# A change to a kernel

A Trainium2 kernel in raw Bass. Each change is traced through the code before it is run; then its result is given, and at the end why.

## The inputs

The reference program's inputs, by name, type and shape:

~~~text
L0_attn_x: float32 [2, 4096, 512]
L0_attn_Wq: float32 [512, 512]
L0_attn_Wk: float32 [512, 512]
L0_attn_Wv: float32 [512, 512]
L0_attn_Wa: float32 [512, 16]
L0_attn_ba: float32 [16]
L0_attn_Wb: float32 [512, 16]
L0_attn_bb: float32 [16]
L0_attn_Wg: float32 [512, 512]
L0_attn_Wo: float32 [512, 512]
L0_attn_g_norm: float32 [512]
L0_ffn_slot_init: float32 [64, 512]
L0_ffn_slot_scale: float32 [64, 1]
L0_ffn_w1: float32 [256, 1024]
L0_ffn_b1: float32 [256]
L0_ffn_w2: float32 [64, 256]
L0_ffn_b2: float32 [64]
L0_ffn_gru_wih: float32 [1536, 512]
L0_ffn_gru_whh: float32 [1536, 512]
L0_ffn_gru_bih: float32 [1536]
L0_ffn_gru_bhh: float32 [1536]
L0_ffn_wv: float32 [512, 512]
L0_ffn_bv: float32 [512]
L0_ffn_wo: float32 [512, 512]
L0_ffn_bo: float32 [512]
L0_ffn_tau: float32 [1]
~~~

## The kernel

This version passes the check below. Parts that the changes do not touch are left out, as marked.

~~~python
import numpy as np
import concourse.bass as bass
from concourse import mybir
from concourse.alu_op_type import AluOpType as ALU
from contextlib import ExitStack
f32 = mybir.dt.float32
i32 = mybir.dt.int32
ACT = mybir.ActivationFunctionType
AX = mybir.AxisListType
B, T, D = 2, 4096, 512
H, HD = 16, 32
NS, HID = 64, 256
P = 128
KC = D // P
NT = T // P
CH = 32
NC = P // CH
BIG = -3.0e38
def build(nc, x, Wq, Wk, Wv, Wa, ba, Wb, bb, Wg, Wo, g_norm, slot_init, slot_scale, w1, b1, w2, b2,
          wih, whh, bih, bhh, wv, bv, wo, bo, tau, out):
    ctx = ExitStack()
    with ctx:
        def sb(name, cols, dt=f32):
            return ctx.enter_context(nc.sbuf_tensor(name, [P, cols], dt))
        def sem(name):
            return ctx.enter_context(nc.semaphore(name))
        def sem2(name):
            return [sem(f"{name}{b}") for b in range(B)]
        x2_dram = nc.dram_tensor("x2_scratch", (B, NT, P, D), f32, kind="Internal").ap()
        at_dram = [nc.dram_tensor(f"alphaT_scratch{m}", (NT, P, P), f32, kind="Internal").ap() for m in range(2)]
        n_dram = nc.dram_tensor("n_scratch", (B, H, P, CH), f32, kind="Internal").ap()
        y_dram = nc.dram_tensor("y_scratch", (B, H, P, CH), f32, kind="Internal").ap()
        wih_dram = nc.dram_tensor("wihT_scratch", (P, 12 * D), f32, kind="Internal").ap()
        vo_dram = nc.dram_tensor("voT_scratch", (P, KC * D), f32, kind="Internal").ap()
# ... lines 35 to 47 left out
        before = sb("before", P)
        upto = sb("upto", P)
        after = sb("after", P)
# ... lines 51 to 71 left out
        scr = [sb(f"scr{b}", D) for b in range(B)]
# ... lines 73 to 79 left out
        kqT = [sb(f"kqT{b}", 2 * D) for b in range(B)]
        qg = [sb(f"qg{b}", 2 * D) for b in range(B)]
        qa = [sb(f"qa{b}", 2 * D) for b in range(B)]
        nn = [sb(f"nn{b}", D) for b in range(B)]
        pk = [sb(f"pk{b}", 2 * D) for b in range(B)]
# ... lines 85 to 88 left out
        sm = [sb(f"sm{b}", 352) for b in range(B)]
        def heads(t, n=1):
            return t[:, 0:n * D].rearrange("p (h e) -> p h e", h=H)
        def bc(col):
            return col.unsqueeze(2).to_broadcast([P, H, HD])
        def allheads(mask):
            return mask.unsqueeze(1).to_broadcast([P, H, HD])
        SMALL = {}
# ... lines 97 to 104 left out
        def s(b, name):
            o, n = SMALL[name]
            return sm[b][:, o:o + n]
        voT = bd[0]
        D33 = [dm[b][:, :].rearrange("p (h e) -> p h e", h=H) for b in range(B)]
        hT = [kn[b][:, 0:2 * P] for b in range(B)]
        rx = [xn, qs]
        AB = [ctx.enter_context(nc.psum_tensor(f"AB{b}", [P, 1024], f32)) for b in range(B)]
        C = [ctx.enter_context(nc.psum_tensor(f"C{b}", [P, 512], f32)) for b in range(B)]
        ST = [ctx.enter_context(nc.psum_tensor(f"ST{b}", [P, 512], f32)) for b in range(B)]
        A = [AB[b][:, 0:512] for b in range(B)]
# ... lines 116 to 121 left out
        dve_own, pool_own, act_own = sem("dve_own"), sem("pool_own"), sem("act_own")
        xin_in, at_in, x2_st, at_st = sem2("xin_in"), sem("at_in"), sem2("x2_st"), sem("at_st")
        each = ("ffn_ps x1 bn xn xT_ps xnT k_ps v_ps ab_ps q_ps g_ps ssk kn v_ev qsq ssq q_ev "
                "zi gate e4 dec_ps draw d33 gram_ps s_ps scp y_ps yq "
                "y3 yT_ps yT x2 rbn rrs rxn rxT_ps rxnT h_ps hT lg_ps top ex al").split()
        shared = ("uw qg wo_ps ksq rs rk rq ez ln la be tanh rhsd cum_ps kd kqt kp qaT yv yrs ysq nn gq_ps "
                  "uw_ps kbd y1_ps xhold ghold rqh").split()
        S = {n: sem2(n) for n in each}
        S.update({n: [sem(n)] * B for n in shared})
        def both(i, b):
            return 2 * i - 1 + b
        sl_ps, sacc, aT_ps, aT = sem("sl_ps"), sem("sacc"), sem("aT_ps"), sem("aT")
        n_out, n_in, y_out, y_in = sem("n_out"), sem("n_in"), sem("y_out"), sem("y_in")
# ... lines 135 to 137 left out
        block = ctx.enter_context(nc.Block())
        def stand_alone(e):
            e.sem_inc(carriers, 1)
        class Own:
            def __init__(self, e, sm_):
                self.e, self.sem, self.base, self.n = e, sm_, 0, 0
            def __call__(self, ins):
                ins.then_inc(self.sem, 1)
                self.n += 1
                self.e.wait_ge(self.sem, self.base + self.n)
# ... lines 148 to 158 left out
        NJ = len(jobs)
        HSJ = [j for j in range(NJ) if jobs[j][3][0] == "hs"][0]
# ... lines 161 to 166 left out
        def wihT_at(k, j):
            n = 3 * k + j
            for buf, cols in wih_region:
                if n < cols:
                    return buf[:, n * D:(n + 1) * D]
                n -= cols
        def woT_at(k):
            return (vk[0], vk[1])[k // 2][:, (k % 2) * D:(k % 2 + 1) * D]
        def dest(j):
            kind, r = jobs[j][3]
            if kind == "w1":
                return w1T[:, :].rearrange("p (k n) -> p k n", k=KC)[:, :, r * P:(r + 1) * P]
            if kind == "w2":
                return w2T[:, :].rearrange("p (k n) -> p k n", k=2)
            if kind == "hs":
                return hsT[:, :].rearrange("p (k n) -> p k n", k=KC)
            if kind == "whh":
                return whh_ring[r % 2][:, :].rearrange("p (k n) -> p k n", k=KC)
            return None
        LD = 16 * 20
# ... lines 187 to 194 left out
        def ring_user(j, n):
            seen = 0
            for jj in range(NJ):
                if jobs[jj][0] is not None:
                    if seen == n - 4:
                        return jj + 1
                    seen += 1
        def ring_no(j):
            return sum(1 for jj in range(j) if jobs[jj][0] is not None)
        def diagonal(b, c):
            return bd[b][CH * c:CH * (c + 1), :].rearrange("p (h m) -> p h m", h=H)[:, :, CH * c:CH * (c + 1)]
        def gh_part(pe, mm, r, j):
            pe.wait_ge(wt_ev, HSJ + 2 + r)
            if r >= 2:
                pe.wait_ge(gh_ev, r - 1)
            for k in range(KC):
                last = mm(C[r % 2][:, 0:P], hsT[:, k * P:(k + 1) * P], whh_ring[r % 2][:, k * P:(k + 1) * P],
                          start=(k == 0), stop=(k == KC - 1))
            last.then_inc(gh_ps, 1)
        giT, gr, gz, gn, ht, hTT = kn[0], qs[0], qs[1], gate[0], gate[1], kn[1]
        NMID = 4
# ... lines 216 to 256 left out
            def load(dst, src):
                sp.dma_start(dst, src, allow_slow_non_contiguous=True).then_inc(ld, 16)
# ... lines 259 to 295 left out
            def load_x(src, n, i, free):
                for b in range(B):
                    if free is not None:
                        sp.wait_ge(free[b], i)
                    sp.dma_start(xin[b][:, :], src[b, bass.ds(n, 1), :, :].rearrange("o p d -> (o p) d"))\
                        .then_inc(xin_in[b], 16)
            def store_at(m, n, count):
                sp.wait_ge(aT, count)
                sp.dma_start(at_dram[m][bass.ds(n, 1), :, :].rearrange("o p d -> (o p) d"), aT_out[:, :])\
                    .then_inc(at_st, 16)
# ... lines 306 to 325 left out
            def load_at(m, n):
                sp.dma_start(aT_in[:, :], at_dram[m][bass.ds(n, 1), :, :].rearrange("o p d -> (o p) d"))\
                    .then_inc(at_in, 16)
            def prefetch(m):
                load_x(x_t, m, m, S["x1"])
                load_at(0, m)
# ... lines 332 to 385 left out
        def _(pe):
# ... lines 387 to 419 left out
            def transpose_to(dst, src):
                for k in range(KC):
                    last = tr(dst[:, k * P:(k + 1) * P], src[:, k * P:(k + 1) * P], ident[:, :])
                return last
            def route_xT(j, n, dst, src):
                for b in range(B):
                    pe.wait_ge(S["rxn"][b], n)
                    if j is not None:
                        pe.wait_ge(S["yT"][b], j)
                    transpose_to(dst[b], src[b]).then_inc(S["rxT_ps"][b], 1)
            def route_hidden(j, n, dst):
                for b in range(B):
                    pe.wait_ge(S["rxnT"][b], n)
                    if j is not None:
                        pe.wait_ge(S["x2"][b], j)
                    for j2 in range(2):
                        for k in range(KC):
                            last = mm(dst[b][:, j2 * P:(j2 + 1) * P], w1T[:, k * HID + j2 * P:k * HID + (j2 + 1) * P],
                                      xnT[b][:, k * P:(k + 1) * P], start=(k == 0), stop=(k == KC - 1))
                    last.then_inc(S["h_ps"][b], 1)
            def route_logits(j, n):
                for b in range(B):
                    if j is None and b == 0:
                        pe.wait_ge(aT, n - 1)
                    pe.wait_ge(S["hT"][b], n)
                    for j2 in range(2):
                        last = mm(Bk[b][:, HID:HID + NS], hT[b][:, j2 * P:(j2 + 1) * P], w2T[:, j2 * NS:(j2 + 1) * NS],
                                  start=(j2 == 0), stop=(j2 == 1))
                    last.then_inc(S["lg_ps"][b], 1)
            def route_slots(j, n, src):
                if j is None:
                    pe.wait_ge(sacc, n - 1)
                for b in range(B):
                    pe.wait_ge(S["al"][b], n)
                    al = alpha[:, b * NS:(b + 1) * NS]
                    mm(A[0][b * NS:(b + 1) * NS, :], al, src[b][:, :], start=True, stop=True)
                    last = mm(A[1][b * NS:(b + 1) * NS, 0:1], al, ones[:, 0:1], start=True, stop=True)
                last.then_inc(sl_ps, 1)
                tr(Bk[0][:, 3 * P:4 * P], alpha[:, :], ident[:, :]).then_inc(aT_ps, 1)
            def pass1_pe(n, odd, more):
                route_logits(None, n)
                if more:
                    route_xT(None, n + 1, C, rx[1 - odd])
                    route_hidden(None, n + 1, ST)
                route_slots(None, n, rx[odd])
# ... lines 465 to 472 left out
            mid(pe, 0)
            def h32(t, c, h, w, o, n):
                return t[CH * c:CH * (c + 1), h * w + o:h * w + o + n]
            def blocks(b, rhs):
                for h in range(H):
                    last = mm(AB[b][:, h * 2 * HD:(h + 1) * 2 * HD], bd[b][:, h * P:(h + 1) * P],
                              rhs[:, h * 2 * HD:(h + 1) * 2 * HD], start=True, stop=True)
                return last
            def project(b, m, dst):
                for k in range(KC):
                    last = mm(dst, xnT[b][:, k * P:(k + 1) * P], w_kvqg[:, (k * 4 + m) * D:(k * 4 + m + 1) * D],
                              start=(k == 0), stop=(k == KC - 1))
                return last
            def first_ffn(m, free, count):
                for b in range(B):
                    if free is not None:
                        pe.wait_ge(S[free][b], count)
                    pe.wait_ge(at_in, 16 * m)
                    mm(C[b][:, :], aT_in[b * NS:(b + 1) * NS, :], sv[b * NS:(b + 1) * NS, :], start=True, stop=True)\
                        .then_inc(S["ffn_ps"][b], 1)
            def first_xT(m):
                for b in range(B):
                    pe.wait_ge(S["xn"][b], m)
                    transpose_to(C[b], xn[b]).then_inc(S["xT_ps"][b], 1)
            def first_k(m):
                for b in range(B):
                    pe.wait_ge(S["xnT"][b], m)
                    project(b, 0, C[b][:, :]).then_inc(S["k_ps"][b], 1)
            def step_pe(n, j, m):
                if n is not None:
                    if j is not None:
                        pe.wait_ge(sacc, j + NT - 1)
                    for b in range(B):
                        for k in range(KC):
                            last = mm(A[b][:, 0:2 * H], xnT[b][:, k * P:(k + 1) * P], w_ab[:, k * 2 * H:(k + 1) * 2 * H],
                                      start=(k == 0), stop=(k == KC - 1))
                        last.then_inc(S["ab_ps"][b], 1)
                    for b in range(B):
                        pe.wait_ge(S["kn"][b], n)
                        project(b, 2, C[b][:, :]).then_inc(S["q_ps"][b], 1)
                if j is not None:
                    pe.wait_ge(aT, j + NT - 1)
                    pe.wait_ge(y_in, 16 * B * NC * j)
                    for b in range(B):
                        pe.wait_ge(S["kp"][b], both(j, b))
                        if n is not None:
                            pe.wait_ge(S["zi"][b], n)
                        else:
                            pe.wait_ge(sacc, j + NT - 1)
                        blocks(b, vk[b]).then_inc(S["uw_ps"][b], 1)
                if n is not None:
                    for b in range(B):
                        pe.wait_ge(S["q_ev"][b], n)
                        project(b, 1, C[b][:, :]).then_inc(S["v_ps"][b], 1)
                if j is not None:
                    for b in range(B):
                        pe.wait_ge(S["uw"][b], both(j, b))
                        pe.wait_ge(S["kd"][b], both(j, b))
                        blocks(b, pk[b]).then_inc(S["gq_ps"][b], 1)
                        pe.wait_ge(S["scp"][b], NC * (j - 1) + 1)
                        stand_alone(pe)
                        for c in range(NC):
                            o = CH * ((c + 1) % NC)
                            for h in range(H):
                                mm(ST[b][o:o + CH, h * HD:(h + 1) * HD], h32(pk[b], c, h, 2 * HD, HD, HD),
                                   h32(u[b], c, h, HD, 0, HD), start=(h == 0), stop=False, skip_group_check=True)
                if n is not None:
                    for b in range(B):
                        pe.wait_ge(S["la"][b], both(n, b))
                        if j is not None:
                            pe.wait_ge(S["qg"][b], both(j, b))
                        for m2, mask in enumerate((before, upto, after, chunk)):
                            last = mm(A[b][:, m2 * H:(m2 + 1) * H], mask[:, :], s(b, "la"), start=True, stop=True)
                        last.then_inc(S["cum_ps"][b], 1)
                        pe.wait_ge(S["v_ev"][b], n)
                        project(b, 3, C[b][:, :]).then_inc(S["g_ps"][b], 1)
                    for b in range(B):
                        pe.wait_ge(S["rhsd"][b], both(n, b))
                        mm(Bk[b][:, :], after[:, :], dr[b][:, :], start=True, stop=True).then_inc(S["dec_ps"][b], 1)
                if j is not None:
                    for b in range(B):
                        if n is not None:
                            pe.wait_ge(S["gate"][b], n)
                        stand_alone(pe)
                        for h in range(H):
                            for c in range(NC):
                                last = mm(h32(C[b], c, h, HD, 0, HD), h32(pk[b], c, h, 2 * HD, 0, CH),
                                          h32(u[b], c, h, HD, 0, HD), start=(h == 0), stop=False, skip_group_check=True)
                        last.then_inc(S["y1_ps"][b], 1)
                if n is not None:
                    for b in range(B):
                        pe.wait_ge(S["kqt"][b], both(n, b))
                        pe.wait_ge(S["kbd"][b], both(n, b))
                        pe.wait_ge(S["e4"][b], n)
                        pe.wait_ge(S["draw"][b], n)
                        blocks(b, kqT[b]).then_inc(S["gram_ps"][b], 1)
                if j is not None:
                    for c in range(NC):
                        for b in range(B):
                            if c == 0:
                                pe.wait_ge(S["qg"][b], both(j, b))
                            pe.wait_ge(S["scp"][b], NC * (j - 1) + c + 1)
                            stand_alone(pe)
                            o = CH * ((c + 1) % NC)
# ... lines 577 to 584 left out
                                last.then_inc(S["y_ps"][b], 1)
                if m is not None:
                    first_ffn(m, "gate" if j is None else "yq", n if j is None else j)
                if j is not None:
                    for b in range(B):
                        if n is not None:
                            pe.wait_ge(S["nn"][b], both(n, b))
                        pe.wait_ge(S["y3"][b], j)
                        transpose_to(A[b], qs[b]).then_inc(S["yT_ps"][b], 1)
                    for b in range(B):
                        pe.wait_ge(S["yT"][b], j)
                        for k in range(KC):
                            last = mm(Bk[b][:, :], xnT[b][:, k * P:(k + 1) * P], w_out[:, k * D:(k + 1) * D],
# ... lines 598 to 624 left out
        def _(sc):
            act = nc.scalar.activation
            own = Own(sc, act_own)
            for j in range(0, NJ):
# ... lines 629 to 638 left out
                else:
                    act(dest(j), view, ACT.Copy).then_inc(wt_ev, 1)
            def move(dst, src, n, ps, done):
                sc.wait_ge(ps, n)
                act(dst, src, ACT.Copy).then_inc(done, 1)
            def route_move_x(n, src):
                for b in range(B):
                    move(xnT[b][:, :], src[b][:, :], n, S["rxT_ps"][b], S["rxnT"][b])
            def route_gelu(n, src):
                for b in range(B):
                    sc.wait_ge(S["h_ps"][b], n)
                    for j in range(2):
                        last = act(hT[b][:, j * P:(j + 1) * P], src[b][:, j * P:(j + 1) * P], ACT.Gelu, bias=h_bias[:, j:j + 1])
                    last.then_inc(S["hT"][b], 1)
            def route_exp(n):
                for b in range(B):
                    sc.wait_ge(S["top"][b], n)
                    act(lgt[b][:, 2 * NS:3 * NS], lgt[b][:, 0:NS], ACT.Exp, bias=s(b, "negm")).then_inc(S["ex"][b], 1)
            def route_aT(n):
                sc.wait_ge(aT_ps, n)
                sc.wait_ge(at_st, 16 * (n - 1))
                act(aT_out[:, :], Bk[0][:, 3 * P:4 * P], ACT.Copy).then_inc(aT, 1)
            sc.wait_ge(ready, 1)
            route_move_x(1, C)
# ... lines 663 to 671 left out
            def move_first(m):
                for b in range(B):
                    move(xnT[b][:, :], C[b][:, :], m, S["xT_ps"][b], S["xnT"][b])
            def square_k(m):
                for b in range(B):
                    sc.wait_ge(S["k_ps"][b], m)
                    act(scr[b][:, :], C[b][:, :], ACT.Square).then_inc(S["ksq"][b], 1)
            def move_state(j, b, c):
                sc.wait_ge(S["s_ps"][b], NC * (j - 1) + c)
                act(ss[b][CH * c:CH * (c + 1), :], ST[b][CH * c:CH * (c + 1), :], ACT.Copy).then_inc(S["scp"][b], 1)
            def step_act(n, j, m):
                if j is not None:
                    for b in range(B):
                        move_state(j, b, 0)
                if n is not None:
                    for b in range(B):
                        sc.wait_ge(S["zi"][b], n)
                        act(s(b, "ez"), s(b, "zi"), ACT.Exp).then_inc(S["ez"][b], 1)
                    for b in range(B):
                        sc.wait_ge(S["q_ps"][b], n)
                        act(qs[b][:, :], C[b][:, :], ACT.Copy)
                        sc.wait_ge(S["ssk"][b], n)
                        act(scr[b][:, :], C[b][:, :], ACT.Square).then_inc(S["q_ev"][b], 1)
                    for b in range(B):
                        sc.wait_ge(S["ez"][b], both(n, b))
                        act(s(b, "ln"), s(b, "ez")[:, 0:H], ACT.Ln, bias=1.0).then_inc(S["ln"][b], 1)
                if j is not None:
                    for b in range(B):
                        sc.wait_ge(S["uw_ps"][b], both(j, b))
                        for c in range(NC):
                            act(diagonal(b, c), heads(AB[b], 2)[CH * c:CH * (c + 1), :, HD:2 * HD], ACT.Copy)
                        act(heads(u[b]), heads(AB[b], 2)[:, :, 0:HD], ACT.Copy).then_inc(S["uw"][b], 1)
                if n is not None:
                    for b in range(B):
                        move(heads(vk[b], 2)[:, :, 0:HD], C[b][:, :].rearrange("p (h e) -> p h e", h=H), n,
                             S["v_ps"][b], S["v_ev"][b])
                    for b in range(B):
                        sc.wait_ge(S["cum_ps"][b], both(n, b))
                        act(s(b, "e4"), A[b][:, 0:4 * H], ACT.Exp).then_inc(S["e4"][b], 1)
                        sc.wait_ge(S["kqt"][b], both(n, b))
                        if j is not None:
                            sc.wait_ge(S["gq_ps"][b], both(j, b))
                        for c in range(NC):
                            last = act(diagonal(b, c), heads(kqT[b], 2)[CH * c:CH * (c + 1), :, 0:HD], ACT.Copy)
                        last.then_inc(S["kbd"][b], 1)
                        sc.wait_ge(S["g_ps"][b], n)
                        sc.wait_ge(S["ssq"][b], n)
                        act(scr[b][:, :], C[b][:, :], ACT.Tanh, scale=0.5).then_inc(S["tanh"][b], 1)
                    for b in range(B):
                        sc.wait_ge(S["dec_ps"][b], n)
                        act(dr[b][:, :], Bk[b][:, :], ACT.Exp).then_inc(S["draw"][b], 1)
                if j is not None:
                    for c in range(1, NC):
                        for b in range(B):
                            move_state(j, b, c)
                    for b in range(B):
                        sc.wait_ge(S["yq"][b], j)
                        act(scr[b][:, :], kn[b][:, :], ACT.Square, accum_out=s(b, "ys")).then_inc(S["ysq"][b], 1)
                    for b in range(B):
                        move(xnT[b][:, :], A[b][:, :], j, S["yT_ps"][b], S["yT"][b])
# ... lines 732 to 755 left out
        def _(pl):
# ... lines 757 to 763 left out
            def power(dst, a, n):
                return g.tensor_tensor(dst, a, half[:, 0:n], ALU.pow)
            def rstd(b, n, bn, rs):
                pl.wait_ge(S[bn][b], n)
                stand_alone(pl)
                own(g.tensor_scalar(s(b, "vs"), s(b, "mv")[:, 1:2], 1e-5, None, ALU.add))
                power(s(b, "rstd"), s(b, "vs"), 1).then_inc(S[rs][b], 1)
# ... lines 771 to 777 left out
            def hold(dst, src):
                return g.tensor_copy(dst, src)
            def step_pool(n, j, m):
                if n is not None:
# ... lines 782 to 784 left out
                    for b in range(B):
                        pl.wait_ge(S["la"][b], both(n, b))
                        g.tensor_tensor(heads(dr[b]), bc(s(b, "la")), allheads(tri[:, :]), ALU.mult).then_inc(S["rhsd"][b], 1)
                    for b in range(B):
                        if j is not None:
                            pl.wait_ge(S["qg"][b], both(j, b))
                        pl.wait_ge(S["e4"][b], n)
                        g.tensor_tensor(heads(qa[b], 2)[:, :, HD:2 * HD], bc(s(b, "e4")[:, 3 * H:4 * H]),
                                        allheads(eye32[:, :]), ALU.mult).then_inc(S["qaT"][b], 1)
# ... lines 794 to 798 left out
                    for b in range(B):
                        pl.wait_ge(S["draw"][b], n)
                        own(g.tensor_tensor(heads(dr[b]), heads(dr[b]), allheads(tri[:, :]), ALU.mult))
                        pl.wait_ge(S["be"][b], both(n, b))
                        stand_alone(pl)
                        g.memset(D33[b][:, :, 0:1], 0.0)
                        g.tensor_tensor(D33[b][:, :, 1:HD + 1], heads(dr[b]), bc(s(b, "be")), ALU.mult).then_inc(S["d33"][b], 1)
                    for b in range(B):
                        own(g.tensor_tensor(s(b, "bel"), s(b, "be"), s(b, "e4")[:, 2 * H:3 * H], ALU.mult))
# ... lines 808 to 841 left out
            def over_k(m):
                for b in range(B):
                    pl.wait_ge(S["ssk"][b], m)
                    power(s(b, "rk"), s(b, "ssk"), H).then_inc(S["rk"][b], 1)
# ... lines 846 to 849 left out
            PER = 1 + 2 * 4
# ... lines 851 to 859 left out
        def _(ve):
# ... lines 861 to 921 left out
            def moments(b, src, bn):
                own(v.bn_stats(s(b, "stats"), src))
                stand_alone(ve)
                v.bn_aggr(s(b, "mv"), s(b, "stats")).then_inc(bn, 1)
            def route_moments(n, src, b):
                if src is xin:
                    ve.wait_ge(xin_in[b], 16 * n)
                else:
                    ve.wait_ge(S["x2"][b], n - NT)
                stand_alone(ve)
                moments(b, src[b][:, :], S["rbn"][b])
            def route_normalise(n, src, dst, b):
                ve.wait_ge(S["rrs"][b], n)
                ts(dst[b][:, :], src[b][:, :], s(b, "mv")[:, 0:1], s(b, "rstd"), ALU.subtract, ALU.mult)\
                    .then_inc(S["rxn"][b], 1)
            def route_top(n):
                for b in range(B):
                    lg, rep = lgt[b][:, 0:NS], lgt[b][:, NS:2 * NS]
                    ve.wait_ge(S["lg_ps"][b], n)
                    own(stt(lg, Bk[b][:, HID:HID + NS], itau[:, :], b2s[:, :], ALU.mult, ALU.add))
                    stand_alone(ve)
                    own(v.max(s(b, "top"), lg))
                    ts(s(b, "negm"), s(b, "top")[:, 0:1], -1.0, None, ALU.mult).then_inc(S["top"][b], 1)
                    stand_alone(ve)
                    own(v.match_replace(out=rep, in_to_replace=s(b, "top"), in_values=lg, imm_value=BIG))
                    own(tt(rep, lg, rep, ALU.not_equal))
            def route_weights(n):
                for b in range(B):
                    e, al = lgt[b][:, 2 * NS:3 * NS], alpha[:, b * NS:(b + 1) * NS]
                    ve.wait_ge(S["ex"][b], n)
                    own(tt(lgt[b][:, 0:NS], e, lgt[b][:, NS:2 * NS], ALU.mult))
                    own(v.tensor_reduce(s(b, "den"), lgt[b][:, 0:NS], AX.X, ALU.add))
                    own(v.reciprocal(s(b, "rden"), s(b, "den")))
                    ve.wait_ge(aT_ps, n - 1)
                    ts(al, lgt[b][:, 0:NS], s(b, "rden"), None, ALU.mult).then_inc(S["al"][b], 1)
            def route_sums(n):
                ve.wait_ge(sl_ps, n)
                tt(slotacc[:, 0:D], slotacc[:, 0:D], A[0][:, :], ALU.add)
                tt(slotacc[:, D:D + 1], slotacc[:, D:D + 1], A[1][:, 0:1], ALU.add).then_inc(sacc, 1)
            def pass1_dve(n, odd, more):
                route_top(n)
                if more:
                    for b in range(B):
                        route_moments(n + 2, xin, b)
                route_weights(n)
                route_sums(n)
                if more:
                    for b in range(B):
                        route_normalise(n + 2, xin, rx[odd], b)
            ROUTE = 2 * (1 + 1 + 1 + 1 + 1 + 3)
# ... lines 972 to 986 left out
            def mid_dve_part(m):
# ... lines 988 to 994 left out
                ve.wait_ge(mid_pe, o_pe + 2)
                tt(gr[:, :], A[0][:, :], gh[:, 0:D], ALU.add).then_inc(mid_dve, 1)
                tt(gz[:, :], A[1][:, :], gh[:, D:2 * D], ALU.add).then_inc(mid_dve, 1)
                own(tt(gn[:, :], C[0][:, :], bih_n[:, :], ALU.add))
                ve.wait_ge(mid_act, o_act + 2)
                own(tt(gr[:, :], gr[:, :], gh[:, 2 * D:3 * D], ALU.mult))
                tt(gn[:, :], gn[:, :], gr[:, :], ALU.add).then_inc(mid_dve, 1)
                ve.wait_ge(mid_act, o_act + 4)
                own(tt(gr[:, :], hs[:, :], gn[:, :], ALU.subtract))
# ... lines 1004 to 1006 left out
                ve.wait_ge(mid_pe, o_pe + 4)
                stt(sv[:, :], Bk[1][:, :], 0.5, bvo[:, :], ALU.mult, ALU.add).then_inc(mid_dve, 1)
            mid_dve_part(0)
            def first_x1(m, held):
                for b in range(B):
                    ve.wait_ge(S["ffn_ps"][b], m)
                    ve.wait_ge(xin_in[b], 16 * (m + NT))
                    if held:
                        ve.wait_ge(S["xhold"][b], both(m - 1, b))
                    tt(xc[b][:, :], xin[b][:, :], C[b][:, :], ALU.add).then_inc(S["x1"][b], 1)
                    ve.wait_ge(S["x1"][b], m)
                    moments(b, xc[b][:, :], S["bn"][b])
                for b in range(B):
                    ve.wait_ge(S["rs"][b], both(m, b))
                    ts(xn[b][:, :], xc[b][:, :], s(b, "mv")[:, 0:1], s(b, "rstd"), ALU.subtract, ALU.mult)\
                        .then_inc(S["xn"][b], 1)
            def invert(n, first, last):
                if n is None:
                    return
                if first == 0:
                    ve.wait_ge(eye_set, n)
                    ve.wait_ge(n_in, 16 * n)
                N = nblk[:, :].rearrange("p (s t) -> p s t", s=CH)
                Y = yblk[:, :].rearrange("p (r t) -> p r t", r=CH)
                for s_ in range(first, last):
                    rows, cols = s_ + 1, CH - 1 - s_
                    o = outer[:, 0:rows * cols].rearrange("p (r t) -> p r t", r=rows)
                    own(tt(o, Y[:, 0:rows, s_:s_ + 1].to_broadcast([P, rows, cols]),
                           N[:, s_:s_ + 1, s_ + 1:CH].to_broadcast([P, rows, cols]), ALU.mult))
                    ins = tt(Y[:, 0:rows, s_ + 1:CH], Y[:, 0:rows, s_ + 1:CH], o, ALU.subtract)
                    if s_ < CH - 2:
                        own(ins)
                    else:
                        ins.then_inc(inv, 1)
            def first_k(m):
                for b in range(B):
                    ve.wait_ge(S["ksq"][b], both(m, b))
                    own(v.tensor_reduce(s(b, "ssk"), heads(scr[b]), AX.X, ALU.add))
                    ts(s(b, "ssk"), s(b, "ssk"), 1e-24, None, ALU.max).then_inc(S["ssk"][b], 1)
                    ve.wait_ge(S["rk"][b], both(m, b))
                    tt(heads(kn[b]), C[b][:, :].rearrange("p (h e) -> p h e", h=H), bc(s(b, "rk")), ALU.mult)\
                        .then_inc(S["kn"][b], 1)
                for b in range(B):
                    ve.wait_ge(S["kn"][b], m)
                    v.transpose(heads(kqT[b], 2)[:, :, 0:HD], heads(kn[b]))
            def step_dve(n, j, m):
                if n is not None:
                    for b in range(B):
# ... lines 1055 to 1057 left out
                        stt(s(b, "zi")[:, 0:H], za, -1.0, za, ALU.mult, ALU.min)
                        ts(s(b, "zi")[:, H:2 * H], zb, -1.0, 80.0, ALU.mult, ALU.min).then_inc(S["zi"][b], 1)
                    for b in range(B):
                        ve.wait_ge(S["q_ev"][b], n)
                        own(v.tensor_reduce(s(b, "ssq"), heads(scr[b]), AX.X, ALU.add))
                        ts(s(b, "ssq"), s(b, "ssq"), 1e-24, None, ALU.max).then_inc(S["ssq"][b], 1)
                        v.transpose(heads(kqT[b], 2)[:, :, HD:2 * HD], heads(qs[b])).then_inc(S["kqt"][b], 1)
                    for b in range(B):
                        ve.wait_ge(S["ln"][b], both(n, b))
# ... lines 1067 to 1069 left out
                if j is not None:
                    for b in range(B):
                        ve.wait_ge(S["gq_ps"][b], both(j, b))
                        ve.wait_ge(S["qaT"][b], both(j, b))
                        tt(qg[b][:, :], qa[b][:, :], AB[b][:, :], ALU.subtract).then_inc(S["qg"][b], 1)
                if n is not None:
                    for b in range(B):
                        ve.wait_ge(S["e4"][b], n)
                        tt(heads(vk[b], 2)[:, :, HD:2 * HD], heads(kn[b]), bc(s(b, "e4")[:, 0:H]), ALU.mult)\
                            .then_inc(S["kp"][b], 1)
                    for b in range(B):
                        ve.wait_ge(S["tanh"][b], both(n, b))
                        if j is not None:
                            ve.wait_ge(S["ghold"][b], both(n - 1, b))
                        stt(gate[b][:, :], scr[b][:, :], 1.0, C[b][:, :], ALU.add, ALU.mult).then_inc(S["gate"][b], 1)
                    for b in range(B):
                        ve.wait_ge(S["gate"][b], n)
                        if j is not None:
                            ve.wait_ge(S["qg"][b], both(j, b))
                        own(tt(heads(scr[b]), heads(qs[b]), bc(s(b, "e4")[:, H:2 * H]), ALU.mult))
                        own(v.transpose(heads(qa[b], 2)[:, :, 0:HD], heads(scr[b])))
                    for b in range(B):
                        ve.wait_ge(S["gram_ps"][b], n)
                        ve.wait_ge(S["d33"][b], n)
                        own(tt(heads(nn[b]), AB[b][:, :].rearrange("p (h e) -> p h e", h=H)[:, :, 0:HD],
                               D33[b][:, :, 0:HD], ALU.mult))
                        tt(heads(pk[b], 2)[:, :, 0:HD], AB[b][:, :].rearrange("p (h e) -> p h e", h=H)[:, :, HD:2 * HD],
                           D33[b][:, :, 1:HD + 1], ALU.mult).then_inc(S["nn"][b], 1)
                invert(n, 0, 10)
                if j is not None:
                    for b in range(B):
                        ve.wait_ge(S["y_ps"][b], j)
                        ve.wait_ge(S["rqh"][b], both(j, b))
                        if n is not None:
                            ve.wait_ge(S["kd"][b], both(n, b))
                        tt(heads(kn[b]), C[b][:, :].rearrange("p (h e) -> p h e", h=H), bc(s(b, "rqh")), ALU.mult)\
                            .then_inc(S["yq"][b], 1)
                    for b in range(B):
                        ve.wait_ge(S["ysq"][b], both(j, b))
                        ts(s(b, "yv"), s(b, "ys"), 1.0 / D, 1e-5, ALU.mult, ALU.add).then_inc(S["yv"][b], 1)
                    for b in range(B):
                        ve.wait_ge(S["yrs"][b], both(j, b))
                        ve.wait_ge(S["ghold"][b], both(j, b))
                        stt(qs[b][:, :], kn[b][:, :], s(b, "yr"), gateh[b][:, :], ALU.mult, ALU.mult).then_inc(S["y3"][b], 1)
                invert(n, 10, 17)
                if j is not None:
                    for b in range(B):
                        ve.wait_ge(S["wo_ps"][b], both(j, b))
                        ve.wait_ge(S["xhold"][b], both(j, b))
                        tt(xh[b][:, :], xh[b][:, :], Bk[b][:, :], ALU.add).then_inc(S["x2"][b], 1)
                        route_moments(j + NT, xh, b)
                        route_normalise(j + NT, xh, qs, b)
                invert(n, 17, 19)
                if m is not None:
                    first_x1(m, True)
                if j is not None:
                    route_top(j + NT)
                    route_weights(j + NT)
                invert(n, 19, 23)
                if m is not None:
                    first_k(m)
                if j is not None:
                    route_sums(j + NT)
                invert(n, 23, CH - 1)
            ve.wait_ge(wih_st, 16 * (len(wih_region) + 1))
            for b in range(B):
                v.memset(bd[b][:, :], 0.0)
                own(v.memset(ST[b][:, :], 0.0))
            first_x1(1, False)
            first_k(1)
            step_dve(1, None, 2)
            PER = ROUTE + 2 * 8 + 2 * (CH - 1) - 1
            base1 = own.n
            with ve.Fori(1, NT - 1) as i:
                own.base, own.n = base1 + PER * (i - 1), 0
                step_dve(i + 1, i, i + 2)
                assert own.n == PER, own.n
            own.base, own.n = 0, base1 + PER * (NT - 2)
# ... lines 1148 to 1150 left out
            with ve.Fori(NT + 1, 2 * NT + 1) as i:
                for b in range(B):
                    ve.wait_ge(S["ffn_ps"][b], i)
                    ve.wait_ge(xin_in[b], 16 * (i + NT))
                    ve.wait_ge(x2_st[b], 16 * (i - 1))
                    tt(xc[b][:, :], xin[b][:, :], C[b][:, :], ALU.add).then_inc(S["x1"][b], 1)
_INS = ['L0_attn_x', 'L0_attn_Wq', 'L0_attn_Wk', 'L0_attn_Wv', 'L0_attn_Wa', 'L0_attn_ba', 'L0_attn_Wb', 'L0_attn_bb',
        'L0_attn_Wg', 'L0_attn_Wo', 'L0_attn_g_norm', 'L0_ffn_slot_init', 'L0_ffn_slot_scale', 'L0_ffn_w1', 'L0_ffn_b1',
        'L0_ffn_w2', 'L0_ffn_b2', 'L0_ffn_gru_wih', 'L0_ffn_gru_whh', 'L0_ffn_gru_bih', 'L0_ffn_gru_bhh', 'L0_ffn_wv',
        'L0_ffn_bv', 'L0_ffn_wo', 'L0_ffn_bo', 'L0_ffn_tau']
_OUTS = [((B, T, D), 'float32')]
def kernel(**inputs):
# ... lines 1163 to 1168 left out
    for name in _INS:
        a = _np.ascontiguousarray(inputs[name])
        arrays[f"in_{name}_dram"] = a
        args.append(nc.dram_tensor(f"in_{name}_dram", a.shape, _mybir.dt.from_np(a.dtype), kind="ExternalInput").ap())
    for i, (shape, dtype) in enumerate(_OUTS):
        dt = _mybir.dt.from_np(_np.dtype(dtype))
        args.append(nc.dram_tensor(f"out_{i}_dram", shape, dt, kind="ExternalOutput").ap())
# ... lines 1176 to 1180 left out
~~~

## The check

Each version is built for the chip and then run in the instruction-level simulator with its race detector on. The run must end, and the outputs must be finite and agree with the reference within bounds. A version can fail by a data race, a semaphore race, a deadlock, NaN or inf, wrong values, a read of memory that it has not written, or a refusal by the build. The simulator fills memory that was never written with NaN and refuses most reads of bytes that still belong to an earlier tile.

## Change 1, to the kernel above

~~~diff
--- before.py
+++ after.py
@@ -125,7 +125,7 @@
                 "zi gate e4 dec_ps draw d33 gram_ps s_ps scp y_ps yq "
                 "y3 yT_ps yT x2 rbn rrs rxn rxT_ps rxnT h_ps hT lg_ps top ex al").split()
         shared = ("uw qg wo_ps ksq rs rk rq ez ln la be tanh rhsd cum_ps kd kqt kp qaT yv yrs ysq nn gq_ps "
-                  "uw_ps kbd y1_ps xhold ghold rqh").split()
+                  "uw_ps kbd pt y1_ps xhold ghold rqh").split()
         S = {n: sem2(n) for n in each}
         S.update({n: [sem(n)] * B for n in shared})
         def both(i, b):
@@ -498,6 +498,14 @@
                 for b in range(B):
                     pe.wait_ge(S["xnT"][b], m)
                     project(b, 0, C[b][:, :]).then_inc(S["k_ps"][b], 1)
+            def update(b, j):
+                pe.wait_ge(S["scp"][b], NC * (j - 1) + 1)
+                stand_alone(pe)
+                for c in range(NC):
+                    o = CH * ((c + 1) % NC)
+                    for h in range(H):
+                        mm(ST[b][o:o + CH, h * HD:(h + 1) * HD], h32(pk[b], c, h, 2 * HD, HD, HD),
+                           h32(u[b], c, h, HD, 0, HD), start=(h == 0), stop=False, skip_group_check=True)
             def step_pe(n, j, m):
                 if n is not None:
                     if j is not None:
@@ -529,13 +537,7 @@
                         pe.wait_ge(S["uw"][b], both(j, b))
                         pe.wait_ge(S["kd"][b], both(j, b))
                         blocks(b, pk[b]).then_inc(S["gq_ps"][b], 1)
-                        pe.wait_ge(S["scp"][b], NC * (j - 1) + 1)
-                        stand_alone(pe)
-                        for c in range(NC):
-                            o = CH * ((c + 1) % NC)
-                            for h in range(H):
-                                mm(ST[b][o:o + CH, h * HD:(h + 1) * HD], h32(pk[b], c, h, 2 * HD, HD, HD),
-                                   h32(u[b], c, h, HD, 0, HD), start=(h == 0), stop=False, skip_group_check=True)
+                    update(0, j)
                 if n is not None:
                     for b in range(B):
                         pe.wait_ge(S["la"][b], both(n, b))
@@ -544,13 +546,24 @@
                         for m2, mask in enumerate((before, upto, after, chunk)):
                             last = mm(A[b][:, m2 * H:(m2 + 1) * H], mask[:, :], s(b, "la"), start=True, stop=True)
                         last.then_inc(S["cum_ps"][b], 1)
-                        pe.wait_ge(S["v_ev"][b], n)
-                        project(b, 3, C[b][:, :]).then_inc(S["g_ps"][b], 1)
+                    pe.wait_ge(S["v_ev"][0], n)
+                    project(0, 3, C[0][:, :]).then_inc(S["g_ps"][0], 1)
                     for b in range(B):
                         pe.wait_ge(S["rhsd"][b], both(n, b))
                         mm(Bk[b][:, :], after[:, :], dr[b][:, :], start=True, stop=True).then_inc(S["dec_ps"][b], 1)
                 if j is not None:
-                    for b in range(B):
+                    update(1, j)
+                if n is not None:
+                    pe.wait_ge(S["v_ev"][1], n)
+                    project(1, 3, C[1][:, :]).then_inc(S["g_ps"][1], 1)
+                for b in range(B):
+                    if n is not None:
+                        pe.wait_ge(S["kqt"][b], both(n, b))
+                        pe.wait_ge(S["kbd"][b], both(n, b))
+                        pe.wait_ge(S["e4"][b], n)
+                        pe.wait_ge(S["draw"][b], n)
+                        blocks(b, kqT[b]).then_inc(S["gram_ps"][b], 1)
+                    if j is not None:
                         if n is not None:
                             pe.wait_ge(S["gate"][b], n)
                         stand_alone(pe)
@@ -559,13 +572,6 @@
                                 last = mm(h32(C[b], c, h, HD, 0, HD), h32(pk[b], c, h, 2 * HD, 0, CH),
                                           h32(u[b], c, h, HD, 0, HD), start=(h == 0), stop=False, skip_group_check=True)
                         last.then_inc(S["y1_ps"][b], 1)
-                if n is not None:
-                    for b in range(B):
-                        pe.wait_ge(S["kqt"][b], both(n, b))
-                        pe.wait_ge(S["kbd"][b], both(n, b))
-                        pe.wait_ge(S["e4"][b], n)
-                        pe.wait_ge(S["draw"][b], n)
-                        blocks(b, kqT[b]).then_inc(S["gram_ps"][b], 1)
                 if j is not None:
                     for c in range(NC):
                         for b in range(B):
@@ -588,7 +594,7 @@
                 if j is not None:
                     for b in range(B):
                         if n is not None:
-                            pe.wait_ge(S["nn"][b], both(n, b))
+                            pe.wait_ge(S["pt"][b], both(n, b))
                         pe.wait_ge(S["y3"][b], j)
                         transpose_to(A[b], qs[b]).then_inc(S["yT_ps"][b], 1)
                     for b in range(B):
@@ -706,20 +712,24 @@
                         move(heads(vk[b], 2)[:, :, 0:HD], C[b][:, :].rearrange("p (h e) -> p h e", h=H), n,
                              S["v_ps"][b], S["v_ev"][b])
                     for b in range(B):
-                        sc.wait_ge(S["cum_ps"][b], both(n, b))
-                        act(s(b, "e4"), A[b][:, 0:4 * H], ACT.Exp).then_inc(S["e4"][b], 1)
                         sc.wait_ge(S["kqt"][b], both(n, b))
                         if j is not None:
                             sc.wait_ge(S["gq_ps"][b], both(j, b))
                         for c in range(NC):
                             last = act(diagonal(b, c), heads(kqT[b], 2)[CH * c:CH * (c + 1), :, 0:HD], ACT.Copy)
                         last.then_inc(S["kbd"][b], 1)
+                    for b in range(B):
+                        sc.wait_ge(S["cum_ps"][b], both(n, b))
+                        act(s(b, "e4"), A[b][:, 0:4 * H], ACT.Exp).then_inc(S["e4"][b], 1)
+                    def tanh_g(b):
                         sc.wait_ge(S["g_ps"][b], n)
                         sc.wait_ge(S["ssq"][b], n)
                         act(scr[b][:, :], C[b][:, :], ACT.Tanh, scale=0.5).then_inc(S["tanh"][b], 1)
+                    tanh_g(0)
                     for b in range(B):
                         sc.wait_ge(S["dec_ps"][b], n)
                         act(dr[b][:, :], Bk[b][:, :], ACT.Exp).then_inc(S["draw"][b], 1)
+                    tanh_g(1)
                 if j is not None:
                     for c in range(1, NC):
                         for b in range(B):
@@ -1038,11 +1048,12 @@
                         own(ins)
                     else:
                         ins.then_inc(inv, 1)
+            def square_sums(m, b):
+                ve.wait_ge(S["ksq"][b], both(m, b))
+                own(v.tensor_reduce(s(b, "ssk"), heads(scr[b]), AX.X, ALU.add))
+                ts(s(b, "ssk"), s(b, "ssk"), 1e-24, None, ALU.max).then_inc(S["ssk"][b], 1)
             def first_k(m):
                 for b in range(B):
-                    ve.wait_ge(S["ksq"][b], both(m, b))
-                    own(v.tensor_reduce(s(b, "ssk"), heads(scr[b]), AX.X, ALU.add))
-                    ts(s(b, "ssk"), s(b, "ssk"), 1e-24, None, ALU.max).then_inc(S["ssk"][b], 1)
                     ve.wait_ge(S["rk"][b], both(m, b))
                     tt(heads(kn[b]), C[b][:, :].rearrange("p (h e) -> p h e", h=H), bc(s(b, "rk")), ALU.mult)\
                         .then_inc(S["kn"][b], 1)
@@ -1091,11 +1102,14 @@
                     for b in range(B):
                         ve.wait_ge(S["gram_ps"][b], n)
                         ve.wait_ge(S["d33"][b], n)
-                        own(tt(heads(nn[b]), AB[b][:, :].rearrange("p (h e) -> p h e", h=H)[:, :, 0:HD],
-                               D33[b][:, :, 0:HD], ALU.mult))
+                        tt(heads(nn[b]), AB[b][:, :].rearrange("p (h e) -> p h e", h=H)[:, :, 0:HD],
+                           D33[b][:, :, 0:HD], ALU.mult).then_inc(S["nn"][b], 1)
+                    for b in range(B):
+                        if j is not None:
+                            ve.wait_ge(S["y1_ps"][b], both(j, b))
                         tt(heads(pk[b], 2)[:, :, 0:HD], AB[b][:, :].rearrange("p (h e) -> p h e", h=H)[:, :, HD:2 * HD],
-                           D33[b][:, :, 1:HD + 1], ALU.mult).then_inc(S["nn"][b], 1)
-                invert(n, 0, 10)
+                           D33[b][:, :, 1:HD + 1], ALU.mult).then_inc(S["pt"][b], 1)
+                invert(n, 0, 14)
                 if j is not None:
                     for b in range(B):
                         ve.wait_ge(S["y_ps"][b], j)
@@ -1111,7 +1125,7 @@
                         ve.wait_ge(S["yrs"][b], both(j, b))
                         ve.wait_ge(S["ghold"][b], both(j, b))
                         stt(qs[b][:, :], kn[b][:, :], s(b, "yr"), gateh[b][:, :], ALU.mult, ALU.mult).then_inc(S["y3"][b], 1)
-                invert(n, 10, 17)
+                invert(n, 14, 20)
                 if j is not None:
                     for b in range(B):
                         ve.wait_ge(S["wo_ps"][b], both(j, b))
@@ -1119,26 +1133,33 @@
                         tt(xh[b][:, :], xh[b][:, :], Bk[b][:, :], ALU.add).then_inc(S["x2"][b], 1)
                         route_moments(j + NT, xh, b)
                         route_normalise(j + NT, xh, qs, b)
-                invert(n, 17, 19)
                 if m is not None:
                     first_x1(m, True)
+                invert(n, 20, 23)
                 if j is not None:
                     route_top(j + NT)
+                invert(n, 23, 26)
+                if j is not None:
                     route_weights(j + NT)
-                invert(n, 19, 23)
+                if m is not None:
+                    square_sums(m, 0)
+                invert(n, 26, CH - 1)
+                if m is not None:
+                    square_sums(m, 1)
+                if j is not None:
+                    route_sums(j + NT)
                 if m is not None:
                     first_k(m)
-                if j is not None:
-                    route_sums(j + NT)
-                invert(n, 23, CH - 1)
             ve.wait_ge(wih_st, 16 * (len(wih_region) + 1))
             for b in range(B):
                 v.memset(bd[b][:, :], 0.0)
                 own(v.memset(ST[b][:, :], 0.0))
             first_x1(1, False)
+            for b in range(B):
+                square_sums(1, b)
             first_k(1)
             step_dve(1, None, 2)
-            PER = ROUTE + 2 * 8 + 2 * (CH - 1) - 1
+            PER = ROUTE + 2 * 7 + 2 * (CH - 1) - 1
             base1 = own.n
             with ve.Fori(1, NT - 1) as i:
                 own.base, own.n = base1 + PER * (i - 1), 0
~~~

### Trace

**Step 1. Inventory.**
- Semaphore list: one new shared semaphore, `pt`.
- PE: `update(b, j)` is factored out and writes `ST[b]` from `pk[b]` and `u[b]`. `update(0)` stays after both `gq_ps`. `update(1)` and the `C[1]` projection for `g` move behind `dec_ps`.
- PE: gram (`AB[b]`) and y1 (`C[b]`) become one loop over b, gram first.
- PE: the yT transposes wait on `pt` instead of `nn`.
- ACT: `kbd` for both b precedes `e4`; `tanh_g(0)`, both `draw`, then `tanh_g(1)`.
- DVE: `square_sums` is split from `first_k`. `nn` is incremented by the first product. The `pk` low-half write goes to its own loop with a `y1_ps` wait and `pt`.
- DVE: the invert pieces are recut, `route_sums` goes before `first_k`, and `PER` loses 2.

**Step 2. Own counts.** The removed `own` is the one on the `nn` product, once per b, so 2 per trip. `2 * 8` becomes `2 * 7`, also 2. `square_sums` keeps one own per b. The invert cuts are 0–14, 14–20, 20–23, 23–26, 26–31: all of 0..30 once, with 2·31−1 owns. `assert own.n == PER` holds. `base1` is taken live after the prologue, which now calls `square_sums(1, b)` twice.

**Step 3. Does the pt write race with y1?** y1 of step j reads `pk[b]` columns 0:CH per head, and DVE writes those columns for n. Formerly y1 preceded gram, so `gram_ps` covered it. Now gram comes first. The added `ve.wait_ge(S["y1_ps"][b], both(j, b))` covers it: for j=1, values 1 and 2; for j=2, 3 and 4; for j=NT−1=31, 61 and 62. PE increments in the order b=0, b=1, so the shared counter is unambiguous. The gq and update reads of `pk` are earlier on PE, and matmuls complete in program order.

**Step 4. Who orders the pk low write before its reader?** The next trip's `blocks(b, pk[b])` reads it. In steady state PE has waited `pt` at yT. In step 1, j is None, so no `pt` wait happens. In step 2, PE waits `S["zi"][b], n` = 2 before the uw blocks. DVE issues that `zi` after the step 1 `pt` products, and VectorE's queue is strict FIFO. The unchanged code already leans on a later increment this way, for example `v.memset(bd[b])` ahead of an owned memset. Moreover, before `zi`, DVE waits on further engine results, among them `rk` through `first_k(2)`.

**Step 5. PSUM AB banks.** A, C and ST with AB make 4+2+2 banks, all eight, so `Bk[b]` has to lie within one of these allocations; its definition is left out. If it is AB's second half: dec writes it after `qg` has been waited for both b in the cum loop; gram waits `e4` (reader of A) and `draw` (reader of Bk). DVE reads the gram in two instructions, `nn` and `pt`; the next AB write is yT, which waits `pt`. The wait on `nn` does not itself cover the second read; `pe.wait_ge(S["pt"][b], both(n, b))` covers it, and so does the `y3` wait behind it, whose increment DVE issues after both products.

**Step 6. C banks.** `v_ev[1]` is waited before `project(1, 3, C[1])`. Tanh and gate read C[1]; y1(1) waits `gate[1]`. Gram(1) does not touch C. The y accumulation into C follows both y1 groups, with no other start into C between. `first_ffn` still waits `yq`.

**Step 7. ST banks and update(1).** It still waits `scp` at NC·(j−1)+1. ACT's next reads wait `s_ps`, produced later on PE. `u[1]` is next written by the following uw, which needs later PE work. What of `pk[1]` upper? Its writer appears to be the Pool `kd` code, in left-out step_pool lines. Formerly `cum_ps`, hence `e4` and `draw`, implied that update(1) was finished; now neither does. `y1_ps` has an increment but no printed waiter in the old text, so any waiter it has is in left-out code. If `kd` waits on it, update(1) is covered, since y1(1) is later on PE. The deciding line is left out, and this remains open risk, not a shown race.

**Step 8. ACT order and deadlock.** `kbd` needs `kqt` and `gq_ps`, both independent of `e4`; gq precedes cum on PE. `tanh_g(0)` needs `g_ps[0]`, issued before dec. `draw` needs `dec_ps`, which needs Pool's `rhsd`. `tanh_g(1)` needs `g_ps[1]`, behind update(1), which needs only the early `scp`. PE gram(0) needs `draw[0]`; y1(0) needs `gate[0]`, hence tanh(0) and an old `ghold`. Gram(1) then needs nothing held by DVE's `pt` wait. DVE finishes both gates, both qa passes and both `nn` before waiting `y1_ps`. No printed cycle.

**Step 9. Scratch buffers.** Tanh into `scr[1]` still waits `ssq[1]`. DVE overwrites `scr[1]` after `gate[1]`. `square_sums(m, 1)` reads `scr[1]` later than before; the following ACT square of q waits `ssk` for that step, and it precedes any other scr write there. `D33` is now read by two DVE instructions; Pool rewrites it after `be` of the next step, issued by DVE after both.

**Step 10. DVE tail.** The order is x2 and route moments, x1, top, weights, ssk0, ssk1, sums, kn. `route_sums` needs `sl_ps`, which needs `al` from both b, already issued. Does PE need `kn(m)` before route_slots? The printed `kn` wait is in the next step_pe, at q; the placement of slots is in left-out lines, but q cannot precede them, since ab waits `sacc`. Pool's `over_k` waits ssk0, then ssk1, both issued before any `rk` wait. `mv` is used by route, then by x1, as before. The final `inv` comes earlier, which only releases SP sooner.

**Step 11. nn consumers.** The store of N needs only `nn[b]`, now incremented on exactly that product. Increments remain b=0, then b=1. `pt` has one producer engine and ordered values 2n−1, 2n. One more semaphore brings the total to roughly 150.

**Step 12. Last trips.** With n=32, j=31, m=None, `square_sums` and `first_k` are skipped. With n=None, j=32: update(0), update(1), y1 without the gate wait, yT without `pt`. Both updates run behind the same `gq_ps` products. Legal operands throughout: only positions change.

**Step 13. Weighing.** No printed line yields a fault. The riskiest new access on printed lines is the `pk` low-half write, closed by the `y1_ps` wait, with the second AB read covered by `pt` and `y3`. The residual doubt is Pool's `kd` write into `pk[1]` against the delayed update(1), a possible data race if its hidden guard is not `y1_ps`. The forecast is a pass.

Verdict before the run: it passes the check (chance of passing: 77 in 100).

### Result

The version passed the check.

## Why change 1 passed

A near version failed with a data race:

~~~text
RaceCondition: Single-core race (core 0)
WRITE(pk0) without proper synchronization with prior op READ(pk0) which is PE instruction #1636, but this WRITE is only synchronized with PE instructions through #1635.
Prior Instruction I-1338 :  PE Matmult out=[dt.float32@C0_set:[[512, 32], [1, 32]]] in=[dt.float32@u0_set:[[512, 32], [1, 32]], dt.float32@pk0_set:[[1024, 32], [1, 32]]] start_tensor_calc=True stop_tensor_calc=False tile_size=(32, 32) tile_position=(0, 0) 
[cut]
~~~

From that version to this one:

~~~diff
--- before.py
+++ after.py
@@ -126,5 +126,5 @@
                 "y3 yT_ps yT x2 rbn rrs rxn rxT_ps rxnT h_ps hT lg_ps top ex al").split()
         shared = ("uw qg wo_ps ksq rs rk rq ez ln la be tanh rhsd cum_ps kd kqt kp qaT yv yrs ysq nn gq_ps "
-                  "uw_ps kbd y1_ps xhold ghold rqh").split()
+                  "uw_ps kbd pt y1_ps xhold ghold rqh").split()
         S = {n: sem2(n) for n in each}
         S.update({n: [sem(n)] * B for n in shared})
@@ -595,5 +595,5 @@
                     for b in range(B):
                         if n is not None:
-                            pe.wait_ge(S["nn"][b], both(n, b))
+                            pe.wait_ge(S["pt"][b], both(n, b))
                         pe.wait_ge(S["y3"][b], j)
                         transpose_to(A[b], qs[b]).then_inc(S["yT_ps"][b], 1)
@@ -1103,8 +1103,11 @@
                         ve.wait_ge(S["gram_ps"][b], n)
                         ve.wait_ge(S["d33"][b], n)
-                        own(tt(heads(nn[b]), AB[b][:, :].rearrange("p (h e) -> p h e", h=H)[:, :, 0:HD],
-                               D33[b][:, :, 0:HD], ALU.mult))
+                        tt(heads(nn[b]), AB[b][:, :].rearrange("p (h e) -> p h e", h=H)[:, :, 0:HD],
+                           D33[b][:, :, 0:HD], ALU.mult).then_inc(S["nn"][b], 1)
+                    for b in range(B):
+                        if j is not None:
+                            ve.wait_ge(S["y1_ps"][b], both(j, b))
                         tt(heads(pk[b], 2)[:, :, 0:HD], AB[b][:, :].rearrange("p (h e) -> p h e", h=H)[:, :, HD:2 * HD],
-                           D33[b][:, :, 1:HD + 1], ALU.mult).then_inc(S["nn"][b], 1)
+                           D33[b][:, :, 1:HD + 1], ALU.mult).then_inc(S["pt"][b], 1)
                 invert(n, 0, 14)
                 if j is not None:
@@ -1157,5 +1160,5 @@
             first_k(1)
             step_dve(1, None, 2)
-            PER = ROUTE + 2 * 8 + 2 * (CH - 1) - 1
+            PER = ROUTE + 2 * 7 + 2 * (CH - 1) - 1
             base1 = own.n
             with ve.Fori(1, NT - 1) as i:
~~~

The place where this could most easily break is the low half of `pk[b]`. The changed loop issues `blocks(b, kqT[b])` for step n before the y1 matmuls of step j. Those matmuls still read `h32(pk[b], c, h, 2 * HD, 0, CH)`. A vector wait on `gram_ps` alone therefore covers PE only through the gram, where the old order had y1 ahead of it.

The line that keeps it right is `ve.wait_ge(S["y1_ps"][b], both(j, b))`, directly before the product that writes `heads(pk[b], 2)[:, :, 0:HD]`. The near version lacked it. Its write came after `gram_ps` only, and the message reports a WRITE(pk0) synchronized "through #1635" against a READ(pk0) that is PE instruction #1636. That read is a Matmult from `u0` and `pk0` into `C0`, a y1 matmul. The writer is cut from the message, but the read has `start_tensor_calc=True` and tile position (0, 0), so it is the first y1 matmul, right behind the gram that `gram_ps` covers. This vector product is the printed `pk` write that waits on `gram_ps`, and the only wait that the passing version adds for a `pk` write stands before it.

Because the second read of `AB[b]` now completes under `pt`, PE waits on `S["pt"][b]` before `transpose_to(A[b], qs[b])`. A wait on `nn` would now cover only the first product. The deciding rule, that a wait covers PE work only up to the matmul carrying the increment, comes from the code and the message.

On a chip. No chip run of this version is shown, and a pass in the simulator leaves that open.

The trace in hindsight. The forecast was right. Step 3 decided it: values 1 and 2, 3 and 4, 61 and 62 recount correctly, and the quoted wait is the one the near version lacked. Step 1 is false where it says that `update(0)` "stays after both `gq_ps`": the old loop issued the update of b=0 before `blocks(1, pk[1])`, so it has moved behind the second one. Step 9 is false where it says that `D33` is "now" read by two vector instructions: the old code read it in the same two products. Neither slip hides a fault. Step 5 is false for the first trip: "the next AB write is yT, which waits `pt`". In `step_pe(1, None, 2)` no yT is issued; among the printed lines the next AB write is the `w_ab` product of step 2, and `xn` of step 2, issued by the vector engine after both products, stands behind its input. Step 7 left open Pool's `kd` write against the delayed `update(1)`; the pass settles that for the simulator, while the guard is not printed. Steps 5, 7, 9, 10 and 11 rest partly on left-out lines (`Bk`, `kd`, `be`, slot placement, the store of N).

To carry over. When a matmul group is moved behind the one whose semaphore a writer waits on, recheck every buffer the moved group reads and make sure that its overwriter's waits cover that group, as that group's own increment or a later matmul's does. When one increment is split over two instructions, recheck which half each old waiter needs.
